# A change to a kernel

A Trainium2 kernel in Tile for eight cores. Each change is traced through the code before it is run; then its result is given, and at the end why.

## The inputs

From the reference program:

~~~python
kernel_name = 'mk_audio_tower_d1_tok_audfeat1024_r4_a91889'
~~~

The reference program's inputs, by name, type and shape, before any split over the cores:

~~~text
x: bfloat16 [64, 125, 256]
L0_tok_h0: bfloat16 [8]
L0_attn_Wq: bfloat16 [256, 256]
L0_attn_bq: bfloat16 [256]
L0_attn_Wk: bfloat16 [256, 256]
L0_attn_bk: bfloat16 [256]
L0_attn_Wv: bfloat16 [256, 256]
L0_attn_bv: bfloat16 [256]
L0_attn_Wo: bfloat16 [256, 256]
L0_attn_bo: bfloat16 [256]
L0_ffn_w_router: bfloat16 [256, 8]
L0_ffn_w1: bfloat16 [8, 256, 1024]
L0_ffn_b1: bfloat16 [8, 1024]
L0_ffn_w2: bfloat16 [8, 1024, 256]
L0_ffn_b2: bfloat16 [8, 256]
~~~

## The kernel

This version passes the check below. Lines that stand in the diff are not repeated here, as marked.

~~~python
import numpy as np
import ml_dtypes
import concourse.bass as bass
import concourse.tile as tile
from concourse import mybir
from concourse.kernels.custom_comms.mesh import tile_mesh_allgather_device
BF = mybir.dt.bfloat16
F32 = mybir.dt.float32
U32 = mybir.dt.uint32
ACT = mybir.ActivationFunctionType
ALU = mybir.AluOpType
AX = mybir.AxisListType
GROUPS = [list(range(8))]
NB = 8
T = 125
S1 = 66
S = 36
NT = NB * S
C = 96
NC3 = 3
D = 256
H = 16
# ... lines 23 to 29 stand in the diff
    bf = ml_dtypes.bfloat16
    parts = {}
    off = 0
    def put(name, arr):
        nonlocal off
        a = np.zeros((128, arr.shape[1]), np.float32)
        a[: arr.shape[0]] = arr
# ... lines 37 to 45 stand in the diff
    eo[:, 0:16] = 1
    eo[:, 48:64] = 1
    put("eo", eo)
    slopes = np.array([1.0 / ((2.0**8) ** (1.0 / H)) ** (k + 1) for k in range(H)], np.float32)
# ... lines 50 to 85 stand in the diff
        cp = es.enter_context(tc.sbuf_pool(name="const", bufs=1))
# ... lines 87 to 105 stand in the diff
        ident = K("ident")
        def load_w(name, eng):
# ... lines 108 to 117 stand in the diff
            nc.gpsimd.dma_start(
# ... lines 119 to 124 stand in the diff
        nc.gpsimd.dma_start(out=wr[:], in_=ins["L0_ffn_w_router"].rearrange("(k p) e -> p k e", p=128))
        b2 = cp.tile([E, D], BF, name="b2")
        nc.gpsimd.dma_start(out=b2[:], in_=ins["L0_ffn_b2"][:, :])
        pid = nc.sync.partition_id()
        pm = cp.tile([8, C], F32, name="pm")
        nc.sync.dma_start(out=pm[:], in_=pm_d[bass.ds(pid, 1), :, :].rearrange("o r c -> (o r) c"))
        w1 = []
        w2 = []
        for e in range(E):
            a = cp.tile([128, 2, HID], BF, name=f"w1_{e}")
            nc.sync.dma_start(out=a[:], in_=ins["L0_ffn_w1"][e].rearrange("(k p) n -> p k n", p=128))
            b = cp.tile([128, 8, D], BF, name=f"w2_{e}")
# ... lines 137 to 213 stand in the diff
                if o <= -S or o >= C:
# ... lines 215 to 237 stand in the diff
                    for k in range(2):
                        nc.tensor.matmul(
                            v_ps[64 * hf : 64 * hf + S, bb, :],
                            xT[:, k, S * b : S * b + S],
                            wv[:, k, 128 * hf : 128 * hf + 128],
                            start=(k == 0),
# ... lines 244 to 450 stand in the diff
                nc.vector.tensor_copy(y[:, c, :], acc(c))
            else:
                nc.scalar.activation(y[:, c, :], acc(c), ACT.Copy)
        every = wk.tile([C, 8, NC3 * D], BF, name="every")
        tile_mesh_allgather_device(
            tc, every[:], y[:].rearrange("p c d -> p (c d)"), "R p f -> S p R f", replica_groups=GROUPS
        )
        for r in range(8):
            eng = nc.sync if r % 2 == 0 else nc.scalar
            eng.dma_start(
                out=out_flat[NT * r : NT * r + NT, :].rearrange("(c p) d -> p c d", p=C),
                in_=every[:, r, :].rearrange("p (c d) -> p c d", c=NC3),
            )
~~~

## The check

Each version is built for the chip and then run in the instruction-level simulator with its race detector on. The run must end, and the outputs must be finite and agree with the reference within bounds. A version can fail by a data race, a semaphore race, a deadlock, NaN or inf, wrong values, a read of memory that it has not written, or a refusal by the build. The simulator fills memory that was never written with NaN and refuses most reads of bytes that still belong to an earlier tile. Tile gives a tile its slot at its first write; tiles of one tag take their slots in the order in which the code first writes them, while other ready work may be reordered; a deadlock over slots is found when the kernel is built.

## Change 1, to the kernel above

~~~diff
--- before.py
+++ after.py
@@ -23,7 +23,8 @@
 E = 8
 HID = 1024
 CAP = 768
-SL = 128
+SL = 104
+NEG = -3.0e38
 def input_shard_spec():
     return {"x": (("core_a", "core_b", "hbm"), None, None)}
 def _consts():
@@ -37,9 +38,6 @@
         parts[name] = (off, arr.shape[1], a)
         off += arr.shape[1]
     put("ident", np.eye(128))
-    i = np.arange(S1)[:, None]
-    put("d1", (np.arange(134)[None, :] == 2 * i + 1).astype(np.float32))
-    put("d2", (np.arange(78)[None, :] == i + 6).astype(np.float32))
     put("lt", (np.arange(C)[:, None] < np.arange(C)[None, :]).astype(np.float32))
     put("iota1", np.tile(np.arange(1, 129)[None, :], (128, 1)))
     eo = np.zeros((128, 64))
@@ -50,36 +48,44 @@
     hi = slopes.astype(bf).astype(np.float32)
     lo = (slopes - hi).astype(bf).astype(np.float32)
     sl = np.zeros((12, C))
-    kp = np.zeros((12, 2, 3, 2, S))
+    kp = np.zeros((12, 2, 4, 3, S))
     for c in range(3):
         for hf in range(2):
             r = 2 * (c * 2 + hf)
             heads = hf * 8 + (C * c + np.arange(C)) // S
             sl[r] = hi[heads]
             sl[r + 1] = lo[heads]
-            kp[r : r + 2, :, c, hf, :] = np.arange(S)
+            kp[r : r + 2, hf, :, c, :] = np.arange(S)
     put("sl", sl)
     put("kp", kp.reshape(12, -1))
     cb = np.concatenate([p[2] for p in parts.values()], axis=1).astype(bf)
     offs = {k: (v[0], v[1]) for k, v in parts.items()}
-    cf = np.zeros((128, 20), np.float32)
+    cf = np.zeros((128, 12), np.float32)
     p = np.arange(128)
     for h in range(8):
         cf[:, h] = 0.25 * (p // 16 == h)
-    cf[:, 8] = (p // 16) % 2 == 0
-    cf[:, 9] = (p // 16) % 2 == 1
-    cf[:, 10] = 1e-5
-    cf[:, 12:20] = np.arange(8)[None, :]
+    cf[:, 8] = 1e-5
     pm = np.zeros((8, 8, C), np.float32)
     for q in range(8):
         pm[q, :q, :] = 1.0
-    return cb, offs, cf, pm
+    cm = np.zeros((S1, 2 * (S1 + T) + T + S), np.float32)
+    rr, ll = np.arange(32) // 8, np.arange(32) % 8
+    rsel = (np.arange(S1)[None, :] % 4 == rr[:, None]).astype(np.float32)
+    tsel = ((np.arange(T)[None, :] + 6 - 2 * rr[:, None]) % 8 == ll[:, None]).astype(np.float32)
+    cm[0:32, 0:S1] = rsel
+    cm[0:32, S1 : S1 + T] = tsel
+    d = np.arange(T)[None, :] - 2 * np.arange(S1)[:, None] + 6
+    band = ((d >= 0) & (d < 8)).astype(np.float32)
+    cm[:, S1 + T : S1 + T + T] = band
+    cm[:, S1 + T + T : S1 + T + T + S] = band[0:S, 0:S1].T
+    return cb, offs, cf, pm, cm.astype(bf)
 def kernel(tc, ins, outs):
     nc = tc.nc
-    cb_np, co, cf_np, pm_np = _consts()
+    cb_np, co, cf_np, pm_np, cm_np = _consts()
     cb_d = nc.inline_tensor(cb_np, name="cb_const")
     cf_d = nc.inline_tensor(cf_np, name="cf_const")
     pm_d = nc.inline_tensor(pm_np, name="pm_const")
+    cm_d = nc.inline_tensor(cm_np, name="cm_const")
     out_flat = outs[0].rearrange("b s d -> (b s) d")
     import contextlib
     with contextlib.ExitStack() as es:
@@ -87,19 +93,28 @@
         wk = es.enter_context(tc.sbuf_pool(name="work", bufs=1))
         rot = es.enter_context(tc.sbuf_pool(name="rot", bufs=3))
         accp = es.enter_context(tc.psum_pool(name="acc", bufs=1))
-        ps = es.enter_context(tc.psum_pool(name="ps", bufs=6))
-        def psum(shape, dt=F32):
-            return ps.tile(shape, dt, name="w", tag="w")
-        h0 = cp.tile([128, 8], BF, name="h0")
-        nc.sync.dma_start(out=h0[:], in_=ins["L0_tok_h0"][:].partition_broadcast(128))
+        psw = es.enter_context(tc.psum_pool(name="psw", bufs=2))
+        pss = es.enter_context(tc.psum_pool(name="pss", bufs=4))
+        def wps(shape, dt=F32):
+            return psw.tile(shape, dt, name="w", tag="w")
+        def sps(shape, dt=F32):
+            return pss.tile(shape, dt, name="s", tag="s")
+        nc.scalar.preload_act_table_set("natural_log_exp_and_others")
+        h0c = cp.tile([32, 1], BF, name="h0c")
+        h0 = ins["L0_tok_h0"]
+        for r in range(4):
+            eng = nc.scalar if r % 2 == 0 else nc.gpsimd
+            eng.dma_start(out=h0c[8 * r : 8 * r + 8, :], in_=h0[:].unsqueeze(1))
         x_sb = cp.tile([T, NB, D], BF, name="x_sb")
         xr = ins["x"].rearrange("b t d -> t b d")
         nc.sync.dma_start(out=x_sb[:, 0:4, :], in_=xr[:, 0:4, :])
-        nc.sync.dma_start(out=x_sb[:, 4:8, :], in_=xr[:, 4:8, :])
+        nc.scalar.dma_start(out=x_sb[:, 4:8, :], in_=xr[:, 4:8, :])
+        cm = cp.tile([S1, cm_np.shape[1]], BF, name="cm")
+        nc.sync.dma_start(out=cm[:], in_=cm_d[:, :])
         cb = cp.tile([128, cb_np.shape[1]], BF, name="cb")
-        nc.scalar.dma_start(out=cb[:], in_=cb_d[:, :])
-        cf = cp.tile([128, 20], F32, name="cf")
-        nc.scalar.dma_start(out=cf[:], in_=cf_d[:, :])
+        nc.sync.dma_start(out=cb[:], in_=cb_d[:, :])
+        cf = cp.tile([128, 12], F32, name="cf")
+        nc.sync.dma_start(out=cf[:], in_=cf_d[:, :])
         def K(name):
             o, n = co[name]
             return cb[:, o : o + n]
@@ -108,10 +123,6 @@
             t = cp.tile([128, 2, D], BF, name=name)
             eng.dma_start(out=t[:], in_=ins[name].rearrange("(k p) n -> p k n", p=128))
             return t
-        wq = load_w("L0_attn_Wq", nc.sync)
-        wk_ = load_w("L0_attn_Wk", nc.sync)
-        wv = load_w("L0_attn_Wv", nc.scalar)
-        wo = load_w("L0_attn_Wo", nc.gpsimd)
         rows = cp.tile([70, 128], BF, name="rows")
         nc.gpsimd.dma_start(out=rows[0:64, :], in_=ins["L0_ffn_b1"].rearrange("e (c p) -> (e c) p", p=128))
         for k, nm in enumerate(["bq", "bk", "bv"]):
@@ -119,6 +130,10 @@
                 out=rows[64 + 2 * k : 66 + 2 * k, :],
                 in_=ins["L0_attn_" + nm].rearrange("(c p) -> c p", p=128),
             )
+        wq = load_w("L0_attn_Wq", nc.sync)
+        wk_ = load_w("L0_attn_Wk", nc.sync)
+        wv = load_w("L0_attn_Wv", nc.sync)
+        wo = load_w("L0_attn_Wo", nc.sync)
         bo = cp.tile([1, D], BF, name="bo")
         nc.gpsimd.dma_start(out=bo[:], in_=ins["L0_attn_bo"][:].unsqueeze(0))
         wr = cp.tile([128, 2, E], BF, name="wr")
@@ -137,77 +152,47 @@
             nc.sync.dma_start(out=b[:], in_=ins["L0_ffn_w2"][e].rearrange("(k p) n -> p k n", p=128))
             w1.append(a)
             w2.append(b)
+        mpad = cp.tile([T, C + S + C], BF, name="mpad")
+        nc.vector.memset(mpad[:], 0.0)
         ones = cp.tile([128, 128], BF, name="ones")
-        nc.gpsimd.memset(ones[:], 1.0)
+        nc.vector.memset(ones[:], 1.0)
         onesd = cp.tile([128, 128], BF, name="onesd")
-        nc.gpsimd.memset(onesd[:], 1.0 / D)
-        onesf = cp.tile([C, 1], F32, name="onesf")
-        nc.gpsimd.memset(onesf[:], 1.0)
-        mpad = cp.tile([T, C + S + C], BF, name="mpad")
-        nc.gpsimd.memset(mpad[:], 0.0)
+        nc.vector.memset(onesd[:], 1.0 / D)
         p_sb = cp.tile([C, NB, 3, 2, 64], BF, name="p_sb")
         nc.gpsimd.memset(p_sb[:], 0.0)
-        warm = wk.tile([1, 1], F32, name="warm")
-        nc.scalar.activation(warm[:], onesf[0:1, 0:1], ACT.Ln)
-        nc.scalar.activation(warm[:], warm[:], ACT.Exp)
-        h0f = cp.tile([128, 8], F32, name="h0f")
-        nc.vector.tensor_copy(h0f[:], h0[:])
-        o1, _ = co["d1"]
-        o2, _ = co["d2"]
-        a1 = wk.tile([S1, T], BF, name="a1")
-        a2 = wk.tile([S1, S], BF, name="a2")
-        for l in range(8):
-            m1 = cb[0:S1, o1 + 7 - l : o1 + 7 - l + T]
-            m2 = cb[0:S1, o2 + l : o2 + l + 2 * S - 1 : 2]
-            for acc, m in ((a1, m1), (a2, m2)):
-                if l == 0:
-                    nc.vector.tensor_scalar(acc[:], m, h0f[0:S1, 0:1], None, ALU.mult)
-                else:
-                    nc.vector.scalar_tensor_tensor(acc[:], m, h0f[0:S1, l : l + 1], acc[:], ALU.mult, ALU.add)
-        mt_ps = psum([T, S])
-        nc.tensor.matmul(mt_ps[:], a1[:], a2[:], start=True, stop=True)
+        v_sb = cp.tile([128, 2, NB, 128], BF, name="v_sb")
+        nc.gpsimd.memset(v_sb[:], 0.0)
+        lg = cp.tile([C, NC3, 16], F32, name="lg")
+        nc.gpsimd.memset(lg[:], NEG)
+        top2 = cp.tile([C, NC3, 8], F32, name="top2")
+        nc.gpsimd.memset(top2[:], NEG)
+        lh = wk.tile([32, S1 + S1], BF, name="lh")
+        h0f = wk.tile([32, 1], F32, name="h0f")
+        nc.vector.tensor_copy(h0f[:], h0c[:])
+        nc.vector.tensor_scalar(lh[:], cm[0:32, 0 : 2 * S1], h0f[:, 0:1], None, ALU.mult)
+        a_ps = wps([S1, T + S])
+        nc.tensor.matmul(a_ps[:, 0:T], lh[:, 0:S1], cm[0:32, S1 : S1 + T], start=True, stop=True, skip_group_check=True)
+        nc.tensor.matmul(a_ps[:, T : T + S], lh[:, S1 : 2 * S1], cm[0:32, 0:S], start=False, stop=True, skip_group_check=True)
+        a12 = wk.tile([S1, T + S], BF, name="a12")
+        nc.vector.tensor_tensor(a12[:], a_ps[:], cm[:, S1 + T : S1 + T + T + S], ALU.mult)
+        mt_ps = wps([T, S])
+        nc.tensor.matmul(mt_ps[:], a12[:, 0:T], a12[:, T : T + S], start=True, stop=True)
         nc.vector.tensor_copy(mpad[:, C : C + S], mt_ps[:])
         mt = mpad[:, C : C + S]
-        nm = wk.tile([T, NB], F32, name="nm")
-        for b in range(NB):
+        nmb = wk.tile([T, NB], BF, name="nmb")
+        nm0 = wk.tile([T, 4], F32, name="nm0")
+        for b in range(4):
             junk = rot.tile([T, D], BF, name="junk")
-            nc.scalar.activation(junk[:], x_sb[:, b, :], ACT.Copy, scale=-1.0 / D, accum_out=nm[:, b : b + 1])
-        nmb = wk.tile([T, NB], BF, name="nmb")
-        nc.vector.tensor_copy(nmb[:], nm[:])
-        bias_ps = psum([128, 70], BF)
-        nc.tensor.transpose(bias_ps[:], rows[:], ident[0:70, 0:70])
-        bias = cp.tile([128, 70], F32, name="bias")
-        nc.vector.tensor_copy(bias[:], bias_ps[:])
-        bvb = cp.tile([128, 2], BF, name="bvb")
-        nc.vector.tensor_copy(bvb[:], bias[:, 68:70])
-        bo_ps = psum([1, D])
-        for k in range(2):
-            nc.tensor.matmul(bo_ps[:], bvb[:, k : k + 1], wo[:, k, :], start=(k == 0), stop=(k == 1))
-        bo2 = cp.tile([1, D], BF, name="bo2")
-        nc.vector.tensor_tensor(bo2[:], bo_ps[:], bo[:], ALU.add)
-        hT = [psum([128, NB, S]) for _ in range(2)]
-        for b in range(NB):
-            for k in range(2):
-                nc.tensor.matmul(hT[k][:, b, :], x_sb[:, b, 128 * k : 128 * k + 128], mt, start=True, stop=False)
-                nc.tensor.matmul(hT[k][:, b, :], nmb[:, b : b + 1].to_broadcast([T, 128]), mt, start=False, stop=True)
-        sq = wk.tile([128, 2, NT], BF, name="sq")
-        for k in range(2):
-            nc.scalar.activation(sq[:, k, :], hT[k][:].rearrange("p b s -> p (b s)"), ACT.Square)
-        var_ps = psum([128, NT])
-        for k in range(2):
-            nc.tensor.matmul(var_ps[:], onesd[:], sq[:, k, :], start=(k == 0), stop=(k == 1))
-        lnv = wk.tile([128, NT], F32, name="lnv")
-        nc.scalar.activation(lnv[:], var_ps[:], ACT.Ln, bias=cf[:, 10:11])
-        rstd = wk.tile([128, NT], F32, name="rstd")
-        nc.scalar.activation(rstd[:], lnv[:], ACT.Exp, scale=-0.5)
-        xT = wk.tile([128, 2, NT], BF, name="xT")
-        for k in range(2):
-            nc.vector.tensor_tensor(xT[:, k, :], hT[k][:].rearrange("p b s -> p (b s)"), rstd[:], ALU.mult)
+            nc.scalar.activation(junk[:], x_sb[:, b, :], ACT.Copy, scale=-1.0 / D, accum_out=nm0[:, b : b + 1])
+        nc.gpsimd.tensor_copy(nmb[:, 0:4], nm0[:])
+        nm1 = wk.tile([T, 4], F32, name="nm1")
+        nc.vector.tensor_reduce(nm1[:], x_sb[:, 4:8, :], axis=AX.X, op=ALU.add)
+        nc.vector.tensor_scalar(nmb[:, 4:8], nm1[:], -1.0 / D, None, ALU.mult)
         accA = accp.tile([C, 2, D], F32, name="accA")
         accB = accp.tile([C, 1, D], F32, name="accB")
         def acc(c):
             return accA[:, c, :] if c < 2 else accB[:, 0, :]
-        for c in range(NC3):
+        def residual(c):
             first = c != 1
             for b in range(NB):
                 o = S * b - C * c
@@ -215,23 +200,96 @@
                     continue
                 nc.tensor.matmul(acc(c), mpad[:, C - o : 2 * C - o], x_sb[:, b, :], start=first, stop=False, skip_group_check=True)
                 first = False
-            nc.tensor.matmul(acc(c), ones[0:1, 0:C], bo2[:], start=False, stop=False, skip_group_check=True)
+        HN = NT // 2
+        xT = wk.tile([128, 2, NT], BF, name="xT")
+        hT = []
+        for g in range(2):
+            h_ = sps([128, 2, 4, S])
+            hT.append(h_)
+            for bb in range(4):
+                b = 4 * g + bb
+                for k in range(2):
+                    nc.tensor.matmul(h_[:, k, bb, :], x_sb[:, b, 128 * k : 128 * k + 128], mt, start=True, stop=False, skip_group_check=True)
+                    nc.tensor.matmul(h_[:, k, bb, :], nmb[:, b : b + 1].to_broadcast([T, 128]), mt, start=False, stop=True, skip_group_check=True)
+            sq = rot.tile([128, 2, HN], BF, name="sq")
+            nc.scalar.activation(sq[:].rearrange("p k s -> p (k s)"), h_[:].rearrange("p k b s -> p (k b s)"), ACT.Square)
+            var_ps = sps([128, HN])
+            for k in range(2):
+                nc.tensor.matmul(var_ps[:], onesd[:], sq[:, k, :], start=(k == 0), stop=(k == 1))
+            lnv = rot.tile([128, HN], F32, name="lnv")
+            nc.scalar.activation(lnv[:], var_ps[:], ACT.Ln, bias=cf[:, 8:9])
+            rstd = rot.tile([128, HN], F32, name="rstd")
+            nc.scalar.activation(rstd[:], lnv[:], ACT.Exp, scale=-0.5)
+            nc.vector.tensor_tensor(
+                xT[:, :, HN * g : HN * g + HN],
+                h_[:].rearrange("p k b s -> p k (b s)"),
+                rstd[:].unsqueeze(1).to_broadcast([128, 2, HN]),
+                ALU.mult,
+            )
+        for c in range(NC3):
+            residual(c)
+        bias_ps = wps([128, 70], BF)
+        nc.tensor.transpose(bias_ps[:], rows[:], ident[0:70, 0:70])
+        bias = cp.tile([128, 70], F32, name="bias")
+        nc.vector.tensor_copy(bias[:], bias_ps[:])
+        bvb = cp.tile([128, 2], BF, name="bvb")
+        nc.vector.tensor_copy(bvb[:], bias[:, 68:70])
+        osl, _ = co["sl"]
+        okp, _ = co["kp"]
+        s_ps = []
+        def open_scores(i):
+            hf = i % 2
+            s_ = sps([C, 4, 3, S])
+            s_ps.append(s_)
+            nc.tensor.matmul(
+                s_[:].rearrange("p b c k -> p (b c k)"), cb[0:12, osl : osl + C], cb[0:12, okp + 432 * hf : okp + 432 * hf + 432],
+                start=True, stop=False, skip_group_check=True,
+            )
         qT = wk.tile([128, 2, NT], BF, name="qT")
         kT = wk.tile([128, 2, NT], BF, name="kT")
         qbd = wk.tile([128, 2, NB, 8, S], BF, name="qbd")
+        def project(w, hf):
+            p_ = wps([128, NT])
+            for k in range(2):
+                nc.tensor.matmul(p_[:], w[:, k, 128 * hf : 128 * hf + 128], xT[:, k, :], start=(k == 0), stop=(k == 1))
+            return p_
+        def spread(hf, h, eng):
+            o = qbd[:, hf, :, h, :]
+            i = qT[:, hf, :].rearrange("p (b s) -> p b s", b=NB)
+            if eng is nc.scalar:
+                nc.scalar.activation(o, i, ACT.Copy, scale=cf[:, h : h + 1])
+            else:
+                eng.tensor_scalar(o, i, cf[:, h : h + 1], None, ALU.mult)
         for hf in range(2):
-            for w, dst, bc in ((wq, qT, 64), (wk_, kT, 66)):
-                p_ = psum([128, NT])
-                for k in range(2):
-                    nc.tensor.matmul(p_[:], w[:, k, 128 * hf : 128 * hf + 128], xT[:, k, :], start=(k == 0), stop=(k == 1))
-                nc.scalar.activation(dst[:, hf, :], p_[:], ACT.Identity, bias=bias[:, bc + hf : bc + hf + 1])
-            for h in range(8):
-                nc.vector.tensor_scalar(
-                    qbd[:, hf, :, h, :], qT[:, hf, :].rearrange("p (b s) -> p b s", b=NB), cf[:, h : h + 1], None, ALU.mult
-                )
-        v_sb = wk.tile([128, NB, 128], BF, name="v_sb")
-        for g in range(2):
-            v_ps = psum([128, 4, 128])
+            qp = project(wq, hf)
+            nc.scalar.activation(qT[:, hf, :], qp[:], ACT.Identity, bias=bias[:, 64 + hf : 65 + hf])
+            kp_ = project(wk_, hf)
+            nc.vector.tensor_scalar(kT[:, hf, :], kp_[:], bias[:, 66 + hf : 67 + hf], None, ALU.add)
+            for h, eng in enumerate((nc.vector, nc.scalar, nc.gpsimd, nc.vector, nc.vector, nc.scalar, nc.vector, nc.vector)):
+                spread(hf, h, eng)
+        def scores(i):
+            g, hf = i // 2, i % 2
+            for bb in range(4):
+                b = 4 * g + bb
+                q2 = qbd[:, hf, b, :, :].rearrange("p h s -> p (h s)")
+                for c in range(3):
+                    nc.tensor.matmul(
+                        s_ps[i][:, bb, c, :], q2[:, C * c : C * c + C], kT[:, hf, S * b : S * b + S],
+                        start=False, stop=False, skip_group_check=True,
+                    )
+            nm = rot.tile([C, 12], BF, name="nmax")
+            s3 = s_ps[i][:].rearrange("p b c k -> p (b c) k")
+            nc.vector.tensor_reduce(nm[:], s3, axis=AX.X, op=ALU.max, negate=True)
+            return nm
+        def expo(i, nm):
+            g, hf = i // 2, i % 2
+            s3 = s_ps[i][:].rearrange("p b c k -> p (b c) k")
+            nc.tensor.matmul(s3, ident[0:C, 0:C], nm[:].unsqueeze(2).to_broadcast([C, 12, S]), start=False, stop=True, skip_group_check=True)
+            nc.scalar.activation(
+                p_sb[:, 4 * g : 4 * g + 4, :, hf, 0:S].rearrange("p b c k -> p (b c) k"), s3, ACT.Exp
+            )
+        def values(g):
+            v_ps = wps([128, 4, 128])
             for bb in range(4):
                 b = 4 * g + bb
                 for hf in range(2):
@@ -244,207 +302,280 @@
                             stop=(k == 1),
                         )
             for hf in range(2):
-                nc.scalar.activation(v_sb[64 * hf : 64 * hf + S, 4 * g : 4 * g + 4, :], v_ps[64 * hf : 64 * hf + S, :, :], ACT.Copy)
+                for par in range(2):
+                    r = slice(64 * hf, 64 * hf + S)
+                    o = v_sb[r, par, 4 * g : 4 * g + 4, :].rearrange("p b (j w) -> p b j w", w=32)[:, :, :, 16 * par : 16 * par + 16]
+                    i = v_ps[r, :, :].rearrange("p b (j w) -> p b j w", w=32)[:, :, :, 16 * par : 16 * par + 16]
+                    if par == 0:
+                        nc.scalar.activation(o, i, ACT.Copy)
+                    else:
+                        nc.vector.tensor_copy(o, i)
         pt_sb = wk.tile([128, NB, 288], BF, name="pt_sb")
-        osl, _ = co["sl"]
-        okp, _ = co["kp"]
-        for g in range(4):
-            s_ps = psum([C, 2, 3, 2, S])
-            sflat = s_ps[:].rearrange("p b c h k -> p (b c h k)")
-            s3 = s_ps[:].rearrange("p b c h k -> p (b c h) k")
-            nc.tensor.matmul(sflat, cb[0:12, osl : osl + C], cb[0:12, okp : okp + 432], start=True, stop=False, skip_group_check=True)
-            for bb in range(2):
-                b = 2 * g + bb
-                for c in range(3):
-                    for hf in range(2):
-                        q2 = qbd[:, hf, b, :, :].rearrange("p h s -> p (h s)")
-                        nc.tensor.matmul(
-                            s_ps[:, bb, c, hf, :], q2[:, C * c : C * c + C], kT[:, hf, S * b : S * b + S],
-                            start=False, stop=False, skip_group_check=True,
-                        )
-            nmax = rot.tile([C, 12], BF, name="nmax")
-            nc.vector.tensor_reduce(nmax[:], s3, axis=AX.X, op=ALU.max, negate=True)
-            nc.tensor.matmul(s3, ident[0:C, 0:C], nmax[:].unsqueeze(2).to_broadcast([C, 12, S]), start=False, stop=True, skip_group_check=True)
-            nc.scalar.activation(
-                p_sb[:, 2 * g : 2 * g + 2, :, :, 0:S].rearrange("p b c h k -> p (b c h) k"), s3, ACT.Exp
-            )
-            pt_ps = psum([128, 2, 288], BF)
+        def transposed(b2):
+            pt_ps = sps([128, 2, 288], BF)
             for bb in range(2):
                 for c in range(3):
-                    src = p_sb[:, 2 * g + bb, c, :, :].rearrange("p h k -> p (h k)")[:, 0 : 64 + S]
+                    src = p_sb[:, 2 * b2 + bb, c, :, :].rearrange("p h k -> p (h k)")[:, 0 : 64 + S]
                     nc.tensor.transpose(pt_ps[0 : 64 + S, bb, C * c : C * c + C], src, ident[0:C, 0:C])
-            nc.vector.tensor_copy(pt_sb[0 : 64 + S, 2 * g : 2 * g + 2, :], pt_ps[0 : 64 + S, :, :])
+            o = pt_sb[0 : 64 + S, 2 * b2 : 2 * b2 + 2, :]
+            if b2 % 2 == 0:
+                nc.vector.tensor_copy(o, pt_ps[0 : 64 + S, :, :])
+            else:
+                nc.scalar.activation(o, pt_ps[0 : 64 + S, :, :], ACT.Copy)
         oeo, _ = co["eo"]
         ctx = wk.tile([128, 2, NB, S], BF, name="ctx")
-        for hf in range(2):
-            r = slice(64 * hf, 64 * hf + S)
-            den = psum([128, NB, S])
-            for j in range(4):
-                for par in range(2):
-                    h = 2 * j + par
-                    nc.tensor.matmul(
-                        den[32 * j : 32 * j + 32, :, :],
-                        cb[r, oeo + 32 * par : oeo + 32 * par + 32],
-                        pt_sb[r, :, S * h : S * h + S],
-                        start=(par == 0),
-                        stop=(par == 1),
-                    )
-            rden = rot.tile([128, NB, S], F32, name="rden")
-            nc.vector.reciprocal(rden[:], den[:])
-            for g in range(2):
-                xp = psum([128, 4, 2, S])
+        def context(g):
+            tiles = []
+            for hf in range(2):
+                xd = (wps if g == 0 else sps)([128, 2, 4, S])
+                tiles.append(xd)
+                r = slice(64 * hf, 64 * hf + S)
+                for j in range(4):
+                    for par in range(2):
+                        h = 2 * j + par
+                        nc.tensor.matmul(
+                            xd[32 * j : 32 * j + 32, 0, :, :],
+                            cb[r, oeo + 32 * par : oeo + 32 * par + 32],
+                            pt_sb[r, 4 * g : 4 * g + 4, S * h : S * h + S],
+                            start=(par == 0), stop=(par == 1), skip_group_check=True,
+                        )
+            for hf in range(2):
+                xd = tiles[hf]
+                r = slice(64 * hf, 64 * hf + S)
                 for bb in range(4):
                     b = 4 * g + bb
                     for j in range(4):
-                        nc.tensor.matmul(
-                            xp[32 * j : 32 * j + 32, bb, :, :].rearrange("p a s -> p (a s)"),
-                            v_sb[r, b, 32 * j : 32 * j + 32],
-                            pt_sb[r, b, 72 * j : 72 * j + 72],
-                            start=True,
-                            stop=True,
-                        )
-                t0 = rot.tile([128, 4, S], F32, name="t0")
-                nc.scalar.activation(t0[:], xp[:, :, 0, :], ACT.Copy, scale=cf[:, 8:9])
-                t1 = rot.tile([128, 4, S], F32, name="t1")
-                nc.vector.scalar_tensor_tensor(t1[:], xp[:, :, 1, :], cf[:, 9:10], t0[:], ALU.mult, ALU.add)
-                nc.vector.tensor_tensor(ctx[:, hf, 4 * g : 4 * g + 4, :], t1[:], rden[:, 4 * g : 4 * g + 4, :], ALU.mult)
+                        for par in range(2):
+                            h = 2 * j + par
+                            nc.tensor.matmul(
+                                xd[32 * j : 32 * j + 32, 1, bb, :],
+                                v_sb[r, par, b, 32 * j : 32 * j + 32],
+                                pt_sb[r, b, S * h : S * h + S],
+                                start=(par == 0), stop=(par == 1), skip_group_check=True,
+                            )
+            for hf in range(2):
+                xd = tiles[hf]
+                lden = rot.tile([128, 4, S], F32, name="lden")
+                nc.scalar.activation(lden[:], xd[:, 0, :, :], ACT.Ln)
+                rden = rot.tile([128, 4, S], F32, name="rden")
+                nc.scalar.activation(rden[:], lden[:], ACT.Exp, scale=-1.0)
+                nc.vector.tensor_tensor(ctx[:, hf, 4 * g : 4 * g + 4, :], xd[:, 1, :, :], rden[:], ALU.mult)
+        for i in range(4):
+            open_scores(i)
+        n0 = scores(0)
+        n1 = scores(1)
+        expo(0, n0)
+        n2 = scores(2)
+        expo(1, n1)
+        n3 = scores(3)
+        transposed(0)
+        transposed(1)
+        expo(2, n2)
+        values(0)
+        expo(3, n3)
+        values(1)
+        context(0)
+        transposed(2)
+        transposed(3)
+        bo_ps = wps([1, D])
+        for k in range(2):
+            nc.tensor.matmul(bo_ps[:], bvb[:, k : k + 1], wo[:, k, :], start=(k == 0), stop=(k == 1))
+        bo2 = cp.tile([1, D], BF, name="bo2")
+        nc.vector.tensor_tensor(bo2[:], bo_ps[:], bo[:], ALU.add)
+        for c in range(NC3):
+            nc.tensor.matmul(acc(c), ones[0:1, 0:C], bo2[:], start=False, stop=False, skip_group_check=True)
         ctxf = ctx[:].rearrange("p h b s -> p h (b s)")
         xn = wk.tile([C, NC3, D], BF, name="xn")
         xnT = wk.tile([128, 2, NT], BF, name="xnT")
         stats = wk.tile([C, NC3, 6], F32, name="stats")
         mv = wk.tile([C, NC3, 2], F32, name="mv")
-        for c in range(NC3):
+        ln2 = wk.tile([C, NC3], F32, name="ln2")
+        rs2 = wk.tile([C, NC3], F32, name="rs2")
+        mx = wk.tile([C, NC3, 8], F32, name="mx")
+        rep = wk.tile([C, NC3, 16], F32, name="rep")
+        selb = wk.tile([C, NC3, E], BF, name="selb")
+        q1 = wk.tile([C, NC3, E], F32, name="q1")
+        q1b = wk.tile([C, NC3, E], BF, name="q1b")
+        olt, _ = co["lt"]
+        lt = cb[0:C, olt : olt + C]
+        oio, _ = co["iota1"]
+        iota1 = cb[0:C, oio : oio + SL]
+        pk = wk.tile([C, NC3, E, SL], BF, name="pk")
+        def out_proj(c):
             for k in range(2):
                 nc.tensor.matmul(acc(c), ctxf[:, k, C * c : C * c + C], wo[:, k, :], start=False, stop=(k == 1), skip_group_check=True)
+        def norm2(c):
             nc.vector.bn_stats(stats[:, c, :], acc(c))
             nc.vector.bn_aggr(mv[:, c, :], stats[:, c, :])
-        ln2 = wk.tile([C, NC3], F32, name="ln2")
-        nc.scalar.activation(ln2[:], mv[:, :, 1], ACT.Ln, bias=cf[0:C, 10:11])
-        rs2 = wk.tile([C, NC3], F32, name="rs2")
-        nc.scalar.activation(rs2[:], ln2[:], ACT.Exp, scale=-0.5)
-        for c in range(NC3):
+            nc.scalar.activation(ln2[:, c : c + 1], mv[:, c, 1:2], ACT.Ln, bias=cf[0:C, 8:9])
+            nc.scalar.activation(rs2[:, c : c + 1], ln2[:, c : c + 1], ACT.Exp, scale=-0.5)
             nc.vector.tensor_scalar(xn[:, c, :], acc(c), mv[:, c, 0:1], rs2[:, c : c + 1], ALU.subtract, ALU.mult)
-        for k in range(2):
-            xt_ps = psum([128, NT], BF)
-            for c in range(NC3):
-                nc.tensor.transpose(xt_ps[:, C * c : C * c + C], xn[:, c, 128 * k : 128 * k + 128], ident[0:C, 0:C])
-            nc.scalar.activation(xnT[:, k, :], xt_ps[:], ACT.Copy)
-        lg_ps = psum([C, NC3, E])
-        for c in range(NC3):
+            xt_ps = sps([128, 2, C], BF)
             for k in range(2):
-                nc.tensor.matmul(lg_ps[:, c, :], xnT[:, k, C * c : C * c + C], wr[:, k, :], start=(k == 0), stop=(k == 1))
-        lg = wk.tile([C, NC3, E], F32, name="lg")
-        nc.vector.tensor_copy(lg[:], lg_ps[:])
-        mx = wk.tile([C, NC3, 8], F32, name="mx")
-        ix = wk.tile([C, NC3, 8], U32, name="ix")
-        ixf = wk.tile([C, NC3, 2], F32, name="ixf")
-        sel = wk.tile([C, NC3, E], F32, name="sel")
-        selb = wk.tile([C, NC3, E], BF, name="selb")
-        for c in range(NC3):
-            nc.vector.max(mx[:, c, :], lg[:, c, :])
-            nc.vector.max_index(ix[:, c, :], mx[:, c, :], lg[:, c, :])
-        nc.vector.tensor_copy(ixf[:], ix[:, :, 0:2])
-        for c in range(NC3):
-            nc.vector.tensor_scalar(sel[:, c, :], cf[0:C, 12:20], ixf[:, c, 0:1], None, ALU.is_equal)
-            nc.vector.scalar_tensor_tensor(selb[:, c, :], cf[0:C, 12:20], ixf[:, c, 1:2], sel[:, c, :], ALU.is_equal, ALU.add)
-        olt, _ = co["lt"]
-        lt = cb[0:C, olt : olt + C]
-        pos = psum([C, NC3, E])
-        for c in range(NC3):
+                nc.tensor.transpose(xt_ps[:, k, :], xn[:, c, 128 * k : 128 * k + 128], ident[0:C, 0:C])
+            nc.scalar.activation(xnT[:, :, C * c : C * c + C], xt_ps[:], ACT.Copy)
+        def route(c):
+            lg_ps = wps([C, E])
+            for k in range(2):
+                nc.tensor.matmul(lg_ps[:], xnT[:, k, C * c : C * c + C], wr[:, k, :], start=(k == 0), stop=(k == 1))
+            nc.vector.tensor_copy(lg[:, c, 0:E], lg_ps[:])
+            nc.vector.max(mx[:, c, :], lg[:, c, 0:E])
+            nc.vector.tensor_copy(top2[:, c, 0:2], mx[:, c, 0:2])
+            nc.vector.match_replace(rep[:, c, :], top2[:, c, :], lg[:, c, :], 3.0e38)
+            nc.vector.tensor_scalar(selb[:, c, :], rep[:, c, 0:E], 1.0e38, None, ALU.is_gt)
+        def place(c):
+            pos = wps([C, E])
             for m in range(c):
-                nc.tensor.matmul(pos[:, c, :], ones[0:C, 0:C], selb[:, m, :], start=(m == 0), stop=False)
-            nc.tensor.matmul(pos[:, c, :], lt, selb[:, c, :], start=(c == 0), stop=True)
-        cnt_ps = psum([1, E])
+                nc.tensor.matmul(pos[:], ones[0:C, 0:C], selb[:, m, :], start=(m == 0), stop=False)
+            nc.tensor.matmul(pos[:], lt, selb[:, c, :], start=(c == 0), stop=True)
+            nc.vector.scalar_tensor_tensor(q1[:, c, :], pos[:], 1.0, selb[:, c, :], ALU.add, ALU.mult)
+        def one_hot(dst, q, c, eng, lo, hi):
+            eng.tensor_tensor(
+                dst[:, c, lo:hi, :],
+                iota1.unsqueeze(1).to_broadcast([C, hi - lo, SL]),
+                q[:, c, lo:hi].unsqueeze(2).to_broadcast([C, hi - lo, SL]),
+                ALU.is_equal,
+            )
+        out_proj(0)
+        norm2(0)
+        context(1)
+        out_proj(1)
+        out_proj(2)
+        route(0)
+        norm2(1)
+        norm2(2)
+        place(0)
+        one_hot(pk, q1, 0, nc.gpsimd, 4, 8)
+        route(1)
+        route(2)
+        place(1)
+        place(2)
+        one_hot(pk, q1, 1, nc.gpsimd, 4, 8)
+        one_hot(pk, q1, 0, nc.vector, 0, 4)
+        one_hot(pk, q1, 1, nc.vector, 0, 4)
+        one_hot(pk, q1, 2, nc.vector, 0, 4)
+        one_hot(pk, q1, 2, nc.gpsimd, 4, 8)
+        cnt_ps = wps([1, E])
         for c in range(NC3):
             nc.tensor.matmul(cnt_ps[:], ones[0:C, 0:1], selb[:, c, :], start=(c == 0), stop=(c == 2))
         cnt = wk.tile([1, E], F32, name="cnt")
         nc.vector.tensor_copy(cnt[:], cnt_ps[:])
+        cmx = wk.tile([1, 1], mybir.dt.int32, name="cmx")
+        nc.vector.tensor_reduce(cmx[:], cnt[:], axis=AX.X, op=ALU.max)
         cnts = wk.tile([8, E], F32, name="cnts")
         tile_mesh_allgather_device(tc, cnts[:], cnt[:], "R p f -> S (R p) f", replica_groups=GROUPS)
-        q1 = wk.tile([C, NC3, E], F32, name="q1")
-        nc.vector.scalar_tensor_tensor(q1[:], pos[:], 1.0, selb[:], ALU.add, ALU.mult)
-        ex = wk.tile([C, NC3, E], F32, name="ex")
-        nmx = wk.tile([C, NC3], F32, name="nmx")
-        nc.vector.tensor_scalar(nmx[:], mx[:, :, 0], -1.0, None, ALU.mult)
-        for c in range(NC3):
-            nc.scalar.activation(ex[:, c, :], lg[:, c, :], ACT.Exp, bias=nmx[:, c : c + 1])
-        nc.vector.tensor_tensor(ex[:], ex[:], selb[:], ALU.mult)
-        gs = wk.tile([C, NC3], F32, name="gs")
-        nc.vector.tensor_reduce(gs[:], ex[:], axis=AX.X, op=ALU.add)
-        nc.vector.reciprocal(gs[:], gs[:])
-        gate = wk.tile([C, NC3, E], F32, name="gate")
-        nc.vector.tensor_tensor(gate[:], ex[:], gs[:].unsqueeze(2).to_broadcast([C, NC3, E]), ALU.mult)
-        pre_ps = psum([C, E])
-        nc.tensor.matmul(pre_ps[:], pm[:], cnts[:], start=True, stop=True)
-        pre = wk.tile([C, E], F32, name="pre")
-        nc.vector.tensor_copy(pre[:], pre_ps[:])
-        gpos = wk.tile([C, NC3, E], F32, name="gpos")
-        nc.vector.tensor_tensor(gpos[:], q1[:], pre[:].unsqueeze(1).to_broadcast([C, NC3, E]), ALU.add)
-        gk = wk.tile([C, NC3, E], F32, name="gk")
-        nc.vector.scalar_tensor_tensor(gk[:], gpos[:], float(CAP) + 0.5, gate[:], ALU.is_lt, ALU.mult)
         gkb = wk.tile([C, NC3, E], BF, name="gkb")
-        nc.vector.tensor_copy(gkb[:], gk[:])
-        gT_ps = psum([E, NT], BF)
-        for c in range(NC3):
-            nc.tensor.transpose(gT_ps[:, C * c : C * c + C], gkb[:, c, :], ident[0:C, 0:C])
-        gT = wk.tile([E, NT], BF, name="gT")
-        nc.vector.tensor_copy(gT[:], gT_ps[:])
-        for c in range(NC3):
-            nc.tensor.matmul(acc(c), gT[:, C * c : C * c + C], b2[:], start=False, stop=False, skip_group_check=True)
-        oio, _ = co["iota1"]
-        iota1 = cb[0:C, oio : oio + 128]
-        def expert_pass(base):
-            q = q1
-            if base:
-                q = rot.tile([C, NC3, E], F32, name="qs")
-                nc.vector.tensor_scalar(q[:], q1[:], -float(base), None, ALU.add)
-            for g in range(2):
-                pk = rot.tile([C, NC3, 4, SL], BF, name="pk")
-                for ee in range(4):
-                    for c in range(NC3):
-                        nc.vector.tensor_scalar(pk[:, c, ee, :], iota1, q[:, c, 4 * g + ee : 4 * g + ee + 1], None, ALU.is_equal)
+        def gates():
+            ex = wk.tile([C, NC3, E], F32, name="ex")
+            nmx = wk.tile([C, NC3], F32, name="nmx")
+            nc.vector.tensor_scalar(nmx[:], mx[:, :, 0], -1.0, None, ALU.mult)
+            for c in range(NC3):
+                nc.scalar.activation(ex[:, c, :], lg[:, c, 0:E], ACT.Exp, bias=nmx[:, c : c + 1])
+            nc.vector.tensor_tensor(ex[:], ex[:], selb[:], ALU.mult)
+            gs = wk.tile([C, NC3], F32, name="gs")
+            nc.vector.tensor_reduce(gs[:], ex[:], axis=AX.X, op=ALU.add)
+            nc.vector.reciprocal(gs[:], gs[:])
+            gate = wk.tile([C, NC3, E], F32, name="gate")
+            nc.vector.tensor_tensor(gate[:], ex[:], gs[:].unsqueeze(2).to_broadcast([C, NC3, E]), ALU.mult)
+            pre_ps = wps([C, E])
+            nc.tensor.matmul(pre_ps[:], pm[:], cnts[:], start=True, stop=True)
+            pre = wk.tile([C, E], F32, name="pre")
+            nc.vector.tensor_copy(pre[:], pre_ps[:])
+            gpos = wk.tile([C, NC3, E], F32, name="gpos")
+            nc.vector.tensor_tensor(gpos[:], q1[:], pre[:].unsqueeze(1).to_broadcast([C, NC3, E]), ALU.add)
+            nc.vector.scalar_tensor_tensor(gkb[:], gpos[:], float(CAP) + 0.5, gate[:], ALU.is_lt, ALU.mult)
+        def gate_bias():
+            gT_ps = wps([E, NT], BF)
+            for c in range(NC3):
+                nc.tensor.transpose(gT_ps[:, C * c : C * c + C], gkb[:, c, :], ident[0:C, 0:C])
+            gT = wk.tile([E, NT], BF, name="gT")
+            nc.vector.tensor_copy(gT[:], gT_ps[:])
+            for c in range(NC3):
+                nc.tensor.matmul(acc(c), gT[:, C * c : C * c + C], b2[:], start=False, stop=False, skip_group_check=True)
+        def expert_pass(pk, after_first=None):
+            xgs = []
+            st = {}
+            def gather(g):
                 xg = rot.tile([128, 2, 4, SL], BF, name="xg")
+                xgs.append(xg)
                 for k in range(2):
-                    xg_ps = psum([128, 4 * SL])
+                    xg_ps = sps([128, 4 * SL])
                     for c in range(NC3):
                         nc.tensor.matmul(
-                            xg_ps[:], xn[:, c, 128 * k : 128 * k + 128], pk[:, c, :, :].rearrange("p e s -> p (e s)"),
+                            xg_ps[:], xn[:, c, 128 * k : 128 * k + 128], pk[:, c, 4 * g : 4 * g + 4, :].rearrange("p e s -> p (e s)"),
                             start=(c == 0), stop=(c == 2),
                         )
-                    nc.scalar.activation(xg[:, k, :, :].rearrange("p e s -> p (e s)"), xg_ps[:], ACT.Copy)
-                for ee in range(4):
-                    e = 4 * g + ee
-                    hid = rot.tile([128, 8, SL], BF, name="hid")
-                    for half in range(2):
-                        h_ps = psum([128, 4, SL])
-                        for cc in range(4):
-                            ch = 4 * half + cc
-                            for k in range(2):
-                                nc.tensor.matmul(
-                                    h_ps[:, cc, :], w1[e][:, k, 128 * ch : 128 * ch + 128], xg[:, k, ee, :],
-                                    start=(k == 0), stop=(k == 1),
-                                )
-                            bcol = bias[:, 8 * e + ch : 8 * e + ch + 1]
-                            if cc % 2 == 0:
-                                nc.scalar.activation(hid[:, ch, :], h_ps[:, cc, :], ACT.Relu, bias=bcol)
-                            else:
-                                nc.vector.tensor_scalar(hid[:, ch, :], h_ps[:, cc, :], bcol, 0.0, ALU.add, ALU.max)
-                    o_ps = psum([SL, D])
-                    for ch in range(8):
-                        nc.tensor.matmul(o_ps[:], hid[:, ch, :], w2[e][:, ch, :], start=(ch == 0), stop=(ch == 7))
-                    o_sb = rot.tile([SL, D], BF, name="o_sb")
-                    nc.scalar.activation(o_sb[:], o_ps[:], ACT.Copy)
-                    pg = rot.tile([C, NC3, SL], BF, name="pg")
-                    for c in range(NC3):
-                        nc.vector.tensor_scalar(pg[:, c, :], iota1, q[:, c, e : e + 1], gk[:, c, e : e + 1], ALU.is_equal, ALU.mult)
-                    pgT_ps = psum([SL, NT], BF)
-                    for c in range(NC3):
-                        nc.tensor.transpose(pgT_ps[:, C * c : C * c + C], pg[:, c, :], ident[0:C, 0:C])
-                    pgT = rot.tile([SL, NT], BF, name="pgT")
-                    nc.vector.tensor_copy(pgT[:], pgT_ps[:])
-                    for c in range(NC3):
-                        nc.tensor.matmul(acc(c), pgT[:, C * c : C * c + C], o_sb[:], start=False, stop=False, skip_group_check=True)
-        expert_pass(0)
+                    dst = xg[:, k, :, :].rearrange("p e s -> p (e s)")
+                    if k == 0:
+                        nc.scalar.activation(dst, xg_ps[:], ACT.Copy)
+                    else:
+                        nc.vector.tensor_copy(dst, xg_ps[:])
+            def up(e):
+                hid = rot.tile([128, 8, SL], BF, name="hid")
+                for half in range(2):
+                    h_ps = sps([128, 4, SL])
+                    for cc in range(4):
+                        ch = 4 * half + cc
+                        for k in range(2):
+                            nc.tensor.matmul(
+                                h_ps[:, cc, :], w1[e][:, k, 128 * ch : 128 * ch + 128], xgs[e // 4][:, k, e % 4, :],
+                                start=(k == 0), stop=(k == 1),
+                            )
+                        bcol = bias[:, 8 * e + ch : 8 * e + ch + 1]
+                        if cc % 2 == 0:
+                            nc.scalar.activation(hid[:, ch, :], h_ps[:, cc, :], ACT.Relu, bias=bcol)
+                        else:
+                            nc.vector.tensor_scalar(hid[:, ch, :], h_ps[:, cc, :], bcol, 0.0, ALU.add, ALU.max)
+                st[e] = [hid]
+            def turn(e):
+                pt_ps = wps([SL, NT], BF)
+                for c in range(NC3):
+                    nc.tensor.transpose(pt_ps[:, C * c : C * c + C], pk[:, c, e, :], ident[0:C, 0:C])
+                pkT = rot.tile([SL, NT], BF, name="pkT")
+                nc.vector.tensor_copy(pkT[:], pt_ps[:])
+                st[e].append(pkT)
+            def down(e):
+                hid = st[e][0]
+                o_ps = wps([SL, D + 1])
+                for c in range(NC3):
+                    nc.tensor.matmul(o_ps[:, D : D + 1], pk[:, c, e, :], gkb[:, c, e : e + 1], start=(c == 0), stop=(c == 2), skip_group_check=True)
+                gcol = rot.tile([SL, 1], F32, name="gcol")
+                nc.vector.tensor_copy(gcol[:], o_ps[:, D : D + 1])
+                for ch in range(8):
+                    nc.tensor.matmul(o_ps[:, 0:D], hid[:, ch, :], w2[e][:, ch, :], start=(ch == 0), stop=(ch == 7), skip_group_check=True)
+                o_sb = rot.tile([SL, D], BF, name="o_sb")
+                nc.scalar.activation(o_sb[:], o_ps[:, 0:D], ACT.Copy, scale=gcol[:, 0:1])
+                st[e].append(o_sb)
+            def combine(e):
+                _, pkT, o_sb = st[e]
+                for c in range(NC3):
+                    nc.tensor.matmul(acc(c), pkT[:, C * c : C * c + C], o_sb[:], start=False, stop=False, skip_group_check=True)
+            gather(0)
+            for e in range(E + 2):
+                if e < E:
+                    up(e)
+                if e == 0:
+                    gather(1)
+                    if after_first is not None:
+                        after_first()
+                if e >= 2:
+                    combine(e - 2)
+                if 1 <= e <= E:
+                    down(e - 1)
+                if e < E:
+                    turn(e)
+        def middle():
+            gates()
+            gate_bias()
+        expert_pass(pk, middle)
+        cm_val = nc.values_load(cmx[0:1, 0:1], min_val=0, max_val=NT)
+        with tc.If(cm_val > SL):
+            for base in (SL, 2 * SL):
+                qs = rot.tile([C, NC3, E], F32, name="qs")
+                nc.vector.tensor_scalar(qs[:], q1[:], -float(base), None, ALU.add)
+                for c in range(NC3):
+                    one_hot(pk, qs, c, nc.vector, 0, 8)
+                expert_pass(pk)
         y = wk.tile([C, NC3, D], BF, name="y")
         for c in range(NC3):
             if c == 1:
~~~

### Trace

1. Hunks in order.
 - `SL` 128→104, `NEG` added.
 - Constants: `d1`/`d2` dropped, `kp` becomes (12,2,4,3,36), `cf` has 12 columns, and a new `cm` is 66×543.
 - Pools: one PSUM tag becomes `psw` (2, tag w) and `pss` (4, tag s).
 - Loads of `h0c`, `x_sb`, `cb`, `cf` and weights change queues.
 - The pooling matrix comes from a matmul, and norm 1 runs in two groups.
 - `residual` becomes a function, still called behind norm 1.
 - Scores are split per half, and values are split by parity.
 - `context` merges denominator and numerator in one bank.
 - Routing uses `match_replace`.
 - `pk` is one tile of all experts, and the gate is applied at `o_sb`.
 - A `tc.If` holds two overflow passes.

2. PSUM capacity. `accA` is 2×256×4 = 2048 B, one bank; `accB` takes one; psw 2 and pss 4. The sum is 8, exactly the bank count. The widest tiles are scores (432 fp32), `h_ps` and `xg_ps` (416), and `o_ps` (257), all within 512.

3. Is the new pooling matrix right? `lh` is `cm[0:32, 0:132]` times h0: 66 columns of `rsel`, then the first 66 of `tsel`.
 - The first product is h0[l] at r = s%4, l = (t+6-2r)%8. Because 2s mod 8 = 2(s%4), this is l = (t-2s+6)%8, and `band` keeps 0..7. The old code had 7-l+t = 2s+1, the same l.
 - The second uses `lh[:, S1:2*S1]` against `rsel[:, 0:36]`, giving l = (s+6-2j)%8. The mask `band[0:S,0:S1].T` is 66×36 and matches.
 - The mask slice is columns 191..351 of 543.

4. `a_ps`: the first matmul has `start=True`, the second `start=False` in columns 125..160. The start clears the bank bits on the three quadrants of 66 rows, so the second finds clear bits and overwrites. The Trainium skill's PSUM page gives exactly this idiom. Both products write the same quadrants, so no stale sum is added.

5. `h0c`: four 8-row DMAs fill rows 0..31 before `tensor_copy(h0f[:], h0c[:])` reads all 32. `nmb` columns 0..3 come from GpSimd out of SBUF `nm0`, 4..7 from VectorE; both halves are written before the `nmb[:, b : b + 1]` reads.

6. Norm 1: each `h_` holds 288 fp32. Each (k,bb) pair is start, then accumulate, adjacent. A later start clears other regions' bits, but those sums are finished. Slots s: h0, var0, h1, var1, four in all. The xT write reads one PSUM and one SBUF input.

7. Does the residual's bank sharing survive the change? c=0 starts `accA`; c=1 has `first` False and finds cleared bits; c=2 starts `accB`. Everything later on acc is `start=False`. The order of the residual matmuls is unchanged within the tile.

8. Scores. Four `open_scores` take all four s slots. Could anything need an s slot before release? `project` and `spread` use w or SBUF only. The next s tile, `transposed(0)`, follows `expo(0)`, which frees slot 0; `transposed(1)` follows `expo(1)`; `transposed(2)` and `(3)` follow the last two. No cycle exists. `nmax` has 3 buffers: n3 is written after `expo(0)` consumed n0.
 Index: i=1 is g=0, hf=1, with `kp[r:r+2, hf, :, c, :]` nonzero only for its hf and c. The opening slice of 432 columns is 4·3·36.

9. `transposed(b2)` for 0 and 1 needs batches 0..3 of both halves, written by expo 0 and 1. Columns 36..63 of `p_sb` are the memset zeros.

10. Values: `v_sb` is zeroed whole, then parity columns 32j+16par..+15 are copied. `context` sums both parities into 32 rows, so row 16par+x carries head 2j+par, since the other parity is zero there.

11. Do row tiles collide in a bank? hf=0 contracts rows 0..35 and hf=1 rows 64..99, but each hf has its own `xd` tile, hence its own bank. Column tiles of one row tile may share a bank. In each quadrant the denominator chain closes before numerator starts clear bits. `Ln` and `Exp(-x)` read all 128 written rows, and the denominators are positive.

12. `out_proj(0)` runs before `context(1)`: it reads ctx tokens 0..95, while group 0 wrote 0..143. `out_proj(1)` and `(2)` come after `context(1)`. The read is covered.

13. Routing. `lg` columns 8..15 and `top2` columns 2..7 hold -3.0e38, below fp32's magnitude limit. The six filler values match among the eight padding entries, so only two real logits become 3.0e38; `rep[:, c, 0:E] > 1e38` selects them. `max` reads columns 0..7 only. Does padding reach `ex`? `gates` uses `lg[:, c, 0:E]`.

14. `one_hot`: on GpSimd every operand is SBUF. iota 1..104 is exact in bf16; unselected q is 0 and never matches. All eight experts and three chunks are filled across the six calls: 0–3 on VectorE, 4–7 on GpSimd for each c.

15. Pipeline in `expert_pass`. At e=0: up(0), gather(1), gates, turn(0). At e=1: up, down(0), turn(1). At e=2: up, combine(0), down(1), turn(2). So `st[0]` is [hid, pkT, o_sb] when unpacked. At e=8: combine(6), down(7); e=9: combine(7). `pkT` has 3 buffers, and turn(3) follows combine(1) and combine(0). `xg` uses two of three.
 `gkb` is produced in `middle` before down(0).

16. `o_ps`: column 256 is summed and copied into `gcol`; then ch=0 starts and clears bits. The column is finished, and `activation` reads only 0..255. The gate now scales the row before combining with the unscaled one-hot, which is algebraically the same.

17. Overflow: bases 104 and 208 cover up to 312 ≥ 288. `cmx` is int32 from a max, not a sum. `values_load` bounds 0..288 hold. The block rewrites `pk` after the first pass has read it; Tile orders that. No collective is inside, so a core-dependent branch cannot strand a peer. `q1b` is never written or read.

18. Moved names: `wo`, `bo` and `bvb` precede `bo2`; `ones` is filled by VectorE; `onesf`, `warm`, `ix` have no remaining reader. `cf[:, 8:9]` is now epsilon in both norms' Ln uses. `v_sb` gains 2 KiB while `pk` shrinks from three rotating buffers to one of 4992 B.

19. Forecast: no fault was found. The riskiest accesses are the shared `xd` bank, closed by one tile per hf, and the int32 max with `tc.If`, plus GpSimd's `is_equal` with mixed dtypes, whose build rules the Trainium skill does not say. A refusal there is the main remaining doubt; a pass is expected.

Verdict before the run: it passes the check (chance of passing: 75 in 100).

### Result

The version was refused by the build.

~~~text
AssertionError: tensor_tensor on nc.gpsimd: is_equal with in0 dt.bfloat16, in1 dt.float32 and out dt.bfloat16 has no Pool-engine datapath: with a floating-point out the Pool engine runs only pow, or add, subtract and mult on floating-point inputs (neuron-cc: NCC_IBIR766 "the Pool engine only supports pow/add/subtract/mult for float TensorTensor", or NCC_IXCG966 / NCC_IXCG083 when in0 is a 32- or 64-bit integer); use nc.vector.tensor_tensor
~~~

## Trying a fix

The message says that `tensor_tensor` with `is_equal` on `nc.gpsimd`, bf16 in0, fp32 in1 and bf16 out, has no Pool datapath: with a floating-point output Pool runs only pow, add, subtract and mult. In `one_hot`, `iota1` is a bf16 slice of `cb`, `q1` is F32 and `pk` is BF. The change set this off by handing `nc.gpsimd` to `one_hot`; the first such call is for chunk 0, experts 4 to 8, and chunks 1 and 2 repeat the slip. Step 14 checked only where the operands lie, and matching their dtypes would not admit the comparison. A repair needs an engine that compares. The three call sites are the place: the other calls already use `nc.vector`, which the message recommends, while Pool's `tensor_scalar` in `spread` is a mult.

~~~diff
--- before.py
+++ after.py
@@ -446,14 +446,14 @@
         norm2(2)
         place(0)
-        one_hot(pk, q1, 0, nc.gpsimd, 4, 8)
+        one_hot(pk, q1, 0, nc.vector, 4, 8)
         route(1)
         route(2)
         place(1)
         place(2)
-        one_hot(pk, q1, 1, nc.gpsimd, 4, 8)
+        one_hot(pk, q1, 1, nc.vector, 4, 8)
         one_hot(pk, q1, 0, nc.vector, 0, 4)
         one_hot(pk, q1, 1, nc.vector, 0, 4)
         one_hot(pk, q1, 2, nc.vector, 0, 4)
-        one_hot(pk, q1, 2, nc.gpsimd, 4, 8)
+        one_hot(pk, q1, 2, nc.vector, 4, 8)
         cnt_ps = wps([1, E])
         for c in range(NC3):
~~~

No comparison remains on Pool, and the same six calls still fill all eight experts of three chunks. No tile, slot or byte is added, and every operand already lies in SBUF. The refusal came while the code was being built, so later lines are untried: the int32 output of `tensor_reduce`, `values_load`, and the two passes inside `tc.If`. Those are the main chance of a second fault; the index arithmetic and the PSUM chains hold when recounted. Chance of passing: 76 in 100.

The patched version passed the check.

The run confirms that the build accepts all six `one_hot` calls on `nc.vector` and that the outputs agree; it was not run on a chip. The patch cures the fault but gives up the split with GpSimd. "Step 14 checked only where the operands lie" is false: it also checked values and coverage. The first GpSimd call covers experts 4 to 7, not "4 to 8", since its upper bound 8 is exclusive. "A repair needs an engine that compares" reads too much into a message about `tensor_tensor`.

## Why change 1 failed

The instruction form, the ALU operation and the operand dtypes together decide whether an engine can run an elementwise step; the build's message gives Pool's list for a `tensor_tensor` with a floating-point out. Before the change these lines were safe because the one-hots were built by `nc.vector.tensor_scalar(..., ALU.is_equal)`, so no compare was issued on GpSimd.

On a chip. The build refuses this version, so no program exists and nothing reaches a chip.

The trace in hindsight. Step 14 went wrong. It tested the GpSimd calls with "every operand is SBUF", with value ranges and with coverage, and took the ALU operation for granted. Memory legality is not operation legality. Engine, instruction form and operation were new together here, which called for a check of its own. Step 19 named the doubt, "GpSimd's `is_equal` with mixed dtypes", yet left it as a remainder and looked at the mix instead of the operation.

Step 2 has a smaller slip, without effect on the result: its list of the widest tiles leaves out `v_ps = wps([128, 4, 128])`, which holds 512 fp32 and fills its bank exactly, still within the limit.

To carry over. When a change moves an elementwise operation to GpSimd, check the operation together with the instruction form and the dtypes: a Pool `tensor_tensor` with a floating-point out runs only pow, or add, subtract and mult on floating-point inputs, so it takes no `is_equal`, even where every operand lies in SBUF.
